# A change to a kernel

A Trainium2 kernel in raw Bass. Each change is traced through the code before it is run; then its result is given, and at the end why.

## The inputs

From the reference program:

~~~python
kernel_name = 'mk_flamingo_gated_d2_seqx_r8_9a86ac'
~~~

The reference program's inputs, by name, type and shape:

~~~text
x: float32 [4, 256, 256]
ctx_512: float32 [4, 256, 64]
g_xattn: float32 [2]
g_ffn: float32 [2]
L0_xattn_W0: float32 [8, 64, 32]
L0_xattn_a_self0: float32 [8, 32]
L0_xattn_a_neigh0: float32 [8, 32]
L0_xattn_b0: float32 [8, 32]
L0_xattn_W1: float32 [8, 256, 32]
L0_xattn_a_self1: float32 [8, 32]
L0_xattn_a_neigh1: float32 [8, 32]
L0_xattn_b1: float32 [8, 32]
L0_ffn_gate_w: float32 [704, 256]
L0_ffn_up_w: float32 [704, 256]
L0_ffn_down_w: float32 [256, 704]
L0_ffn_gate_s: float32 [704]
L0_ffn_up_s: float32 [704]
L0_ffn_down_s: float32 [256]
L1_xattn_Wq: float32 [64, 64]
L1_xattn_Wk: float32 [64, 64]
L1_xattn_gamma_raw: float32 []
L1_ffn_gate_w: float32 [8, 256]
L1_ffn_w1: float32 [8, 512, 256]
L1_ffn_w2: float32 [8, 256, 512]
L1_ffn_w3: float32 [8, 512, 256]
~~~

## The kernel

This version passes the check below. Parts that the changes do not touch are left out, as marked.

~~~python
from contextlib import ExitStack
import concourse.bass as bass
from concourse import mybir
F32, I32, U32, BF16 = mybir.dt.float32, mybir.dt.int32, mybir.dt.uint32, mybir.dt.bfloat16
ALU = mybir.AluOpType
ACT = mybir.ActivationFunctionType
AX = mybir.AxisListType
P = 128
B, N, C = 4, 256, 256
T = B * N // P
D = 64
H, FO = 8, 32
# ... lines 13 to 25 left out
HT = T // 2
# ... lines 27 to 36 left out
def build(nc, x_in, ctx_in, ctxT_in, g_xattn, g_ffn, gamma, w0_in, w0T_in, b0_in, w1_in, w1T_in, a_in, b1_in,
          gw_in, uw_in, dw_in, gs_in, us_in, ds_in, wq_in, wk_in, rg_in, e1_in, e3_in, e2_in,
          out, force_general=False):
    xn3_dram = nc.dram_tensor("xn3_rows", [B * N, C], F32, kind="Internal").ap()
    ctx = ExitStack()
    with ctx:
# ... lines 43 to 46 left out
        PS = ctx.enter_context(nc.psum_tensor("PS", [P, 8, 512], F32))
        ident = sb("ident", [P, P])
        ones = sb("ones", [P, P])
        before = sb("before", [P, P])
# ... lines 51 to 56 left out
        x = sb("x", [P, T, C])
# ... lines 58 to 62 left out
        b1 = sb("b1", [P, C])
# ... lines 64 to 71 left out
        dw = e2[:, 5 * 1024:5 * 1024 + IT * C].rearrange("p (k n) -> p k n", k=IT)
# ... lines 73 to 76 left out
        dsr = sb("dsr", [P, C])
# ... lines 78 to 90 left out
        zb = sb("zb", [P, HT * C])
        zc = sb("zc", [P, HT * C])
        xn = sb("xn", [P, HT, C])
# ... lines 94 to 103 left out
        a2 = sb("a2", [P, T, N])
# ... lines 105 to 126 left out
        gmin = sb("gmin", [P, 2, 2])
        flag = sb("flag", [P, 3], I32)
# ... lines 129 to 136 left out
        gout = feat[0][:, 2:4, 0:C]
# ... lines 138 to 177 left out
        xg = [zc[:, q * C:(q + 1) * C] for q in range(2)]
        hh = [hT[:, q, :] for q in range(2)]
        hhT = [hT[:, 2 + q, :] for q in range(2)]
        yv = [hT[:, 4, q * C:(q + 1) * C] for q in range(2)]
        xgT = [hT[:, 5, q * C:(q + 1) * C].rearrange("p (k n) -> p k n", k=2) for q in range(2)]
# ... lines 183 to 202 left out
        sim_copied = sem("sim_copied")
# ... lines 204 to 213 left out
        a2T_done = sem("a2T_done")
# ... lines 215 to 235 left out
        bad_counted = sem("bad_counted")
        flag_ready = sem("flag_ready")
# ... lines 238 to 241 left out
        ffn_g_done = sem("ffn_g_done")
        ffn_u_done = sem("ffn_u_done")
        ffn_tanh = sem("ffn_tanh")
        ffn_h_ready = sem("ffn_h_ready")
        down_done = sem("down_done")
        down_read = sem("down_read")
        rows_stored = sem("rows_stored")
        out_stored = sem("out_stored")
        scores_done = sem("scores_done")
        scores_read = sem("scores_read")
        d_ready = sem("d_ready")
        ek_ready = sem("ek_ready")
        onehots_ready = sem("onehots_ready")
        count_done = sem("count_done")
        rank_done = sem("rank_done")
        rh_ready = sem("rh_ready")
        ph_ready = sem("ph_ready")
        eoff_ready = sem("eoff_ready")
        blocks_ready = sem("blocks_ready")
        list_done = sem("list_done")
        list_ready = sem("list_ready")
        coef_ready = sem("coef_ready")
        gidx_set = sem("gidx_set")
        gathered = [sem(f"gathered{q}") for q in range(2)]
        xgT_done = sem("xgT_done")
        xgT_copied = sem("xgT_copied")
        up1_done = sem("up1_done")
        up3_done = sem("up3_done")
        silu_tanh = sem("silu_tanh")
        w_ready = sem("w_ready")
        gated = sem("gated")
        hhT_done = sem("hhT_done")
        hhT_copied = sem("hhT_copied")
        y_done = sem("y_done")
        y_scaled = sem("y_scaled")
        sidx_set = sem("sidx_set")
# ... lines 278 to 284 stand in the diff
                     ("graph_hidden", 0), ("hidden_elu", 0), ("sims", 0), ("graph_hot", 1), ("spread", 0),
                     ("logits", 0),
                     ("scales", 0), ("graph_first", 1), ("count", 0), ("graph_feat", 0), ("move", 1),
                     ("graph_hidden", 1), ("hidden_elu", 1), ("count", 1), ("graph_out", 0),
# ... lines 289 to 301 stand in the diff
        order = lambda names: {stage: n for n, stage in enumerate(s for s in SCHEDULE if s[0] in names)}
        LN = order(("pick", "norm_ffn", "attn_stats", "moe_stats"))
        XT = order(("turn_ffn", "turn_moe"))
        HEAD_STEPS = 12
        PRE_STEPS, MID_STEPS, POST_STEPS = 3, 7, 5
        BATCH_STEPS = PRE_STEPS + MID_STEPS + POST_STEPS + 2 * H * HEAD_STEPS
        def pairs_in_use(engine):
            engine.wait_ge(blocks_ready, 1)
            return engine.value_load(blocks[0:1, 1:2], min_val=PAIRS_MIN, max_val=PAIRS_MAX)
        block = ctx.enter_context(nc.Block())
        @block.sync
        def _(sp):
            xv = x_in.rearrange("(t p) c -> p t c", p=P)
            sp.dma_start(x[:, 0:HT, :], xv[:, 0:HT, :]).then_inc(x_loaded[0], 16)
            sp.dma_start(ctxT[:, :], ctxT_in).then_inc(qk_loaded, 16)
            sp.dma_start(ctx_s[:, :, :], ctx_in.rearrange("(t p) d -> p t d", p=P)).then_inc(ctx_loaded, 16)
            sp.dma_start(w0x[:, 0:H * FO], w0_in).then_inc(gat_loaded, 16)
            sp.dma_start(w1x[:, :, 0:H * FO], w1_in.rearrange("(k p) n -> p k n", p=P)).then_inc(gat_loaded, 16)
            sp.dma_start(b0[:, :], b0_in).then_inc(gat_loaded, 16)
            sp.dma_start(b1[:, :], rows(b1_in)).then_inc(gat_loaded, 16)
            sp.dma_start(x[:, HT:T, :], xv[:, HT:T, :]).then_inc(x_loaded[1], 16)
            full = INTER // P
            for w, src in ((gw, gw_in), (uw, uw_in)):
                sp.dma_start(w[:, :, :], src.rearrange("(k p) n -> p k n", p=P)).then_inc(ffn_loaded, 16)
            for v, src in ((gs, gs_in), (us, us_in)):
                sp.dma_start(v[:, :], src).then_inc(ffn_loaded, 16)
            sp.dma_start(dw[:, 0:full, :], dw_in[0:full * P, :].rearrange("(k p) n -> p k n", p=P))\
              .then_inc(ffn_loaded, 16)
            sp.dma_start(dw[0:INTER - full * P, full, :], dw_in[full * P:INTER, :]).then_inc(ffn_loaded, 16)
            sp.dma_start(dsr[:, :], rows(ds_in)).then_inc(ffn_loaded, 16)
            sp.dma_start(rg[:, :, :], rg_in.rearrange("(k p) n -> p k n", p=P)).then_inc(router_loaded, 16)
            def load_expert(e):
                for w, src in ((e1, e1_in), (e3, e3_in), (e2, e2_in)):
                    sp.dma_start(w[:, e * 1024:(e + 1) * 1024], src[e]).then_inc(experts_loaded, 16)
# ... lines 336 to 354 left out
        def _(pool):
            done = [0]
            def own(ins):
                done[0] += 1
                ins.then_inc(pool_done, 1)
                pool.wait_ge(pool_done, done[0])
            pool.memset(ones[:, :], 1.0).then_inc(consts, 1)
            pool.memset(nhalf[:, :], -0.5).then_inc(consts, 1)
            pool.memset(one8[:, :], 1.0).then_inc(consts, 1)
            own(pool.memset(ident[:, :], 0.0))
            pool.affine_select(out=ident[:, :], in_=ident[:, :], compare_op=ALU.not_equal, fill=1.0,
# ... lines 366 to 369 left out
            small = dict(allow_small_or_imprecise_dtypes=True)
# ... lines 371 to 378 left out
            pool.memset(zc[:, 0:2 * C], 0.0).then_inc(consts, 1)
# ... lines 380 to 382 left out
            for (name, i), n in LN.items():
                if (name, i) == ("norm_ffn", 0):
# ... lines 385 to 387 left out
                first, tiles = (PARTS[i][0] % HT, PARTS[i][1]) if name in ("attn_stats", "moe_stats") else (0, HT)
# ... lines 389 to 399 left out
            def scatter(j, q):
# ... lines 401 to 404 left out
                pool.indirect_dma_start(
                    out=out, out_offset=bass.IndirectOffsetOnAxis(ap=sidx[q][:, 0:1], axis=0),
                    in_=yv[q], in_offset=None,
                    bounds_check=bound, oob_is_err=False, compute_op=ALU.add).then_inc(scattered[q], 16)
# ... lines 409 to 439 left out
        def _(act):
# ... lines 441 to 472 left out
            def count(n):
                act.wait_ge(guess_ready, n + 1)
                for t in range(T):
                    ins = act.activation(a2[:, t, :], sim[:, t, :], ACT.Sign, bias=bar[:, n, t:t + 1],
                                         accum_out=signs[:, t:t + 1])
                ins.then_inc(row_counted, 1)
            def sigmoids(h):
                act.wait_ge(row_counted, 2)
                act.activation(a2[:, :, :], sim[:, :, :], ACT.Tanh, scale=0.5).then_inc(act_done, 1)
                act.wait_ge(act_done, 1)
                act.activation(a2[:, :, :], a2[:, :, :], copy, bias=1.0).then_inc(sig_ready, 1)
# ... lines 484 to 497 left out
            def graph_feat(h):
# ... lines 499 to 518 left out
            def graph_check(h):
                act.wait_ge(flag_ready, h + 1)
                r = act.value_load(flag[0:1, h:h + 1], min_val=0, max_val=1)
                with act.If(r):
                    general_path(h)
            def turn_ffn(h):
                act.wait_ge(xnT_done, XT["turn_ffn", h] + 1)
                act.activation(xnT[:, h, :, :], PS[:, 6:8, :], copy).then_inc(xnT_copied, 1)
            def turn_moe(p):
                t, n = PARTS[p]
                bank, at = TURN_BANK[p], (t % HT) * P
                act.wait_ge(xnT_done, XT["turn_moe", p] + 1)
                act.wait_ge(ffn_u_done, IT * (t // HT + 1))
                act.activation(xnT[:, t // HT, :, at:at + n * P], PS[:, bank:bank + 2, 0:n * P], copy)\
                   .then_inc(xnT_copied, 1)
            def ffn_up(h, it):
# ... lines 535 to 543 left out
            steps = dict(queries=queries, sims=sims, count=count, logits=logits, sigmoids=sigmoids, graph_hot=graph_hot, graph_first=graph_first,
                         graph_hidden=graph_hidden, graph_feat=graph_feat, graph_out=graph_out,
                         graph_check=graph_check, turn_ffn=turn_ffn, ffn_up=ffn_up, turn_moe=turn_moe)
            for name, *at in SCHEDULE:
                if name in steps:
                    steps[name](*at)
# ... lines 550 to 563 left out
            def scale_y(j, q):
                act.wait_ge(y_done, j + 1)
                act.wait_ge(coef_ready, 1)
                act.activation(yv[q], PS[:, 6 + q, 0:C], copy,
# ... lines 568 to 592 left out
        def _(dve):
            done = [0]
            def own(ins):
                done[0] += 1
                ins.then_inc(dve_done, 1)
                dve.wait_ge(dve_done, done[0])
# ... lines 599 to 604 left out
            def stats(src, tiles=HT, at=0):
# ... lines 606 to 611 left out
                dve.tensor_scalar(veps[:, at:at + tiles], mv[:, at:at + tiles, 1], EPS, None, ALU.add)\
# ... lines 613 to 616 left out
            FILL = {("norm_ffn", 0): 2, ("graph_elu", 1): 1, ("norm_ffn", 1): 1, ("ffn_up", 0, 0): 1,
                    ("ffn_up", 0, 1): 1, ("ffn_up", 0, 2): 1, ("ffn_up", 0, 3): 1, ("ffn_up", 0, 4): 9}
            def half(t, h):
                return t[:, h * HT:(h + 1) * HT, :]
            def spread(h):
# ... lines 622 to 632 left out
            def move(n):
                dve.wait_ge(row_counted, n)
                own(dve.tensor_scalar(step[:, :], signs[:, :], 0.5 / SLOPES[n - 1],
                                      (N / 2 - AIM) / SLOPES[n - 1], ALU.mult, ALU.add))
# ... lines 637 to 639 left out
            def below():
                own(dve.tensor_scalar(guess[:, :], guess[:, :], -1.0, None, ALU.mult))
                for t in range(0, T, 2):
                    pair = ((0, t), (1, t + 1))
                    for q, i in pair:
                        ins = dve.tensor_scalar(work[:, q, :], sim[:, i, :], guess[:, i:i + 1], 0.0, ALU.is_ge, ALU.add,
# ... lines 646 to 648 left out
                    for q, i in pair:
                        n = mark(dve.scalar_tensor_tensor(out=work[:, q, :], in0=work[:, q, :], scalar=-HUGE,
                                                          in1=sim[:, i, :], op0=ALU.mult, op1=ALU.add))
# ... lines 652 to 664 left out
                own(dve.tensor_scalar(above[:, :], above[:, :], -1.0, float(TOPK - 1), ALU.mult, ALU.add))
                own(dve.tensor_tensor(which[:, :, :], iota_16[:, :].unsqueeze(1).to_broadcast([P, T, 16]),
                                      above[:, :].unsqueeze(2).to_broadcast([P, T, 16]), ALU.is_equal))
                own(dve.tensor_reduce(found[:, 0, :], which[:, :, :], AX.X, ALU.add))
                own(dve.tensor_tensor(which[:, :, :], which[:, :, :], top16[:, :, :], ALU.mult))
                own(dve.tensor_reduce(bar[:, 3, :], which[:, :, :], AX.X, ALU.add))
                own(dve.tensor_reduce(found[:, 1, 0:1], found[:, 0, :], AX.X, ALU.min))
                dve.tensor_scalar(found[:, 1, 1:2], found[:, 1, 0:1], -1.0, 1.0 if not force_general else 2.0,
                                  ALU.mult, ALU.add).then_inc(found_ready, 1)
# ... lines 674 to 697 left out
            def keep(h):
                if h == 0:
                    search(STEPS)
                    dve.wait_ge(lost_counted, 1)
                    dve.tensor_scalar(flag[:, 2:3], PS[:, 6, 0:1], 1.0, None, ALU.min).then_inc(lost_ready, 1)
                    dve.wait_ge(lost_ready, 1)
                    with dve.If(dve.value_load(flag[0:1, 2:3], min_val=0, max_val=1)):
                        search_in_full()
                    dve.wait_ge(sig_ready, 1)
                for t in range(h * HT, (h + 1) * HT):
                    dve.scalar_tensor_tensor(out=a2[:, t, :], in0=sim[:, t, :], scalar=bar[:, 3, t:t + 1],
                                             in1=a2[:, t, :], op0=ALU.is_ge, op1=ALU.mult).then_inc(a2_ready, 1)
            def pick(h):
# ... lines 711 to 713 left out
                stats(half(x, h))
                deviations(LN["pick", h])
# ... lines 716 to 730 left out
                own(dve.tensor_scalar(lead[:, 0, :], lead[:, 0, :], ULPS, LEAD, ALU.mult, ALU.add))
                own(dve.tensor_tensor(good[:, h, 0:HT], lead[:, 1, :], lead[:, 0, :], ALU.is_gt))
            def scales(h):
                dve.wait_ge(gates_tanh, 1)
                own(dve.tensor_scalar(cc[:, 0:1], tg[:, 4:5], 0.5, 0.5, ALU.mult, ALU.add))
                own(dve.tensor_scalar(cc[:, 1:2], cc[:, 0:1], -1.0, 1.0, ALU.mult, ALU.add))
# ... lines 737 to 742 left out
            def hidden_elu(h):
                dve.wait_ge(h0_exp, h + 1)
                own(dve.tensor_scalar(z[h][:, :], z[h][:, :], 1.0, 1.0, ALU.min, ALU.subtract))
                for k in range(2):
                    ins = dve.scalar_tensor_tensor(out=h0T[h][:, k, :], in0=PS[:, BANK[h] + k, :],
                                                   scalar=b0[:, k:k + 1], in1=z[h][:, k * HN:(k + 1) * HN], op0=ALU.add, op1=ALU.max)
                ins.then_inc(h0_ready, 1)
            def graph_feat(h):
# ... lines 751 to 753 left out
                own(dve.scalar_tensor_tensor(out=gsm[:, 0:n].rearrange("p (t n) -> p t n", t=HT),
                                             in0=half(st0, h), scalar=-1.0, in1=half(st0, h),
# ... lines 756 to 760 left out
                own(dve.tensor_reduce(gmin[:, h, 0:1], good[:, h, :], AX.X, ALU.min))
                dve.tensor_scalar(gmin[:, h, 1:2], gmin[:, h, 0:1], -1.0, 1.0 if not force_general else 2.0,
                                  ALU.mult, ALU.add).then_inc(good_ready, 1)
# ... lines 764 to 768 left out
            def add_graph(h):
                xh = half(xr, h).rearrange("p t c -> p (t c)")
                dve.scalar_tensor_tensor(out=xh, in0=z[h][:, :], scalar=tg[:, 0:1], in1=xh,
                                         op0=ALU.mult, op1=ALU.add).then_inc(graph_over, 1)
                dve.wait_ge(graph_over, h + 1)
            def general_path(h):
# ... lines 775 to 778 left out
                def heads(start, at, b):
                    with dve.Fori(0, H) as hd:
                        k = start + hd * HEAD_STEPS + at
                        dve.wait_ge(g, k)
                        for m in range(2):
                            ins = dve.tensor_scalar(gD[:, m, :], ident[:, :],
# ... lines 785 to 787 left out
                        for m in range(2):
                            ins = dve.tensor_scalar(gEa[:, m, :], PS[:, 6, 0:N],
                                                    gfeat[:, m, bass.ds(hd + H * FO, 1)], None, ALU.add)
# ... lines 791 to 795 left out
                        dve.tensor_tensor(gEb[:, :, :].rearrange("p a b -> p (a b)"),
                                          gEb[:, :, :].rearrange("p a b -> p (a b)"),
                                          mask[h].rearrange("p a b -> p (a b)")[:, bass.ds(b * (2 * N), 2 * N)],
                                          ALU.add).then_inc(g, 1)
# ... lines 800 to 810 left out
                with dve.Fori(0, 2) as b:
                    start = b * BATCH_STEPS + 1
                    dve.wait_ge(g, start)
                    dve.tensor_copy(gctxT[:, :], ctxT[:, bass.ds(b * N + h * HN, N)]).then_inc(g, 1)
                    dve.wait_ge(g, start + 2)
                    dve.tensor_copy(gfeat[:, :, :], PS[:, 6:8, 0:WX]).then_inc(g, 1)
                    heads(start, PRE_STEPS, b)
                    k = start + (PRE_STEPS + H * HEAD_STEPS)
                    dve.wait_ge(g, k + 1)
                    for m in range(2):
                        ins = dve.tensor_scalar(gEa[:, m, :], PS[:, 6, m * N:(m + 1) * N], b0[:, m:m + 1], 0.0,
                                                ALU.add, ALU.min)
                    ins.then_inc(g, 1)
                    dve.wait_ge(g, k + 3)
                    dve.tensor_scalar(gEa[:, :, :], gEb[:, :, :], -1.0, None, ALU.add).then_inc(g, 1)
                    dve.wait_ge(g, k + 4)
                    for m in range(2):
                        ins = dve.scalar_tensor_tensor(out=gout[:, m, :], in0=PS[:, 6, m * N:(m + 1) * N],
                                                       scalar=b0[:, m:m + 1], in1=gEa[:, m, :],
                                                       op0=ALU.add, op1=ALU.max)
                    ins.then_inc(g, 1)
                    dve.wait_ge(g, k + 6)
                    dve.tensor_copy(gfeat[:, :, :], PS[:, 6:8, 0:WX]).then_inc(g, 1)
                    heads(start, PRE_STEPS + H * HEAD_STEPS + MID_STEPS, b)
                    k = start + (PRE_STEPS + 2 * H * HEAD_STEPS + MID_STEPS)
                    dve.wait_ge(g, k)
                    dve.tensor_tensor(gout[:, :, :], gout[:, :, :], b1[:, :].unsqueeze(1).to_broadcast([P, 2, C]),
                                      ALU.add).then_inc(g, 1)
                    dve.wait_ge(g, k + 1)
                    dve.tensor_scalar(gEa[:, :, :], gout[:, :, :], 0.0, None, ALU.min).then_inc(g, 1)
                    dve.wait_ge(g, k + 3)
                    dve.tensor_scalar(gEa[:, :, :], gEb[:, :, :], -1.0, None, ALU.add).then_inc(g, 1)
                    dve.wait_ge(g, k + 4)
                    dve.tensor_tensor(z[h][:, bass.ds(b * (2 * C), 2 * C)].rearrange("p (a c) -> p a c", a=2),
                                      gEa[:, :, :], gout[:, :, :], ALU.max).then_inc(g, 1)
                dve.wait_ge(g, 1 + 2 * BATCH_STEPS)
            def graph_check(h):
                dve.wait_ge(bad_counted, h + 1)
                dve.tensor_scalar(flag[:, h:h + 1], PS[:, 3, 0:1], 1.0, None, ALU.min).then_inc(flag_ready, 1)
                dve.wait_ge(flag_ready, h + 1)
                r = dve.value_load(flag[0:1, h:h + 1], min_val=0, max_val=1)
                with dve.If(r):
                    general_path(h)
                add_graph(h)
            def normalise(t, tiles):
                for i in range(t % HT, t % HT + tiles):
                    ins = dve.tensor_scalar(xn[:, i, :], xr[:, t - t % HT + i, :], mv[:, i, 0:1], rstd[:, i:i + 1],
                                            ALU.subtract, ALU.mult)
                return ins
            def norm_ffn(h):
                if h == 1:
                    dve.wait_ge(xnT_done, 1)
                stats(half(xr, h))
                deviations(LN["norm_ffn", h])
                normalise(h * HT, HT).then_inc(xn_ready, 1)
            def ffn_up(h, it):
                n = h * IT + it
                M = min(P, INTER - it * P)
                dve.wait_ge(ffn_tanh, n + 1)
                own(dve.scalar_tensor_tensor(out=wbuf[0:M, n % 2, :], in0=th[0:M, n % 2, :], scalar=1.0,
                                             in1=PS[0:M, n % 2, :], op0=ALU.add, op1=ALU.mult))
                dve.wait_ge(ffn_u_done, n + 1)
                if h == 1:
                    dve.wait_ge(down_done, 1)
                dve.scalar_tensor_tensor(out=hT[0:M, it, :], in0=wbuf[0:M, n % 2, :], scalar=cgu[0:M, it:it + 1],
                                         in1=PS[0:M, 2 + n % 2, :], op0=ALU.mult, op1=ALU.mult)\
                   .then_inc(ffn_h_ready, 1)
# ... lines 878 to 884 stand in the diff
                                  PS[:, bank:bank + n // 2, :].rearrange("p b (t c) -> p (b t) c", t=2),
                                  dsr[:, :].unsqueeze(1).to_broadcast([P, n, C]), ALU.mult).then_inc(down_read, 1)
                dve.wait_ge(down_read, p + 1)
                own(dve.tensor_tensor(xp, xp, y, ALU.add))
# ... lines 889 to 894 stand in the diff
                cols = slice(t % HT, t % HT + n)
                own(dve.tensor_scalar(rs[:, 0, 0:n], rstd[:, cols], cc[:, 2:3], None, ALU.mult))
                dve.scalar_tensor_tensor(out=rs[:, 1, 0:n], in0=mv[:, cols, 0], scalar=-1.0, in1=rs[:, 0, 0:n],
                                         op0=ALU.mult, op1=ALU.mult)
                own(dve.tensor_scalar(rs[:, 2, 0:n], rs[:, 0, 0:n], 1.0, None, ALU.add))
                for i in range(n):
# ... lines 901 to 910 stand in the diff
            def moe_stats(p):
                t, n = PARTS[p]
                stats(xr[:, t:t + n, :], n, t % HT)
            def norm_moe(p):
                t, n = PARTS[p]
                if p == 0:
                    dve.wait_ge(xnT_done, XT["turn_ffn", 1] + 1)
                else:
                    dve.wait_ge(rows_stored, 16)
                    dve.wait_ge(xnT_done, XT["turn_moe", 0] + 1)
                deviations(LN["moe_stats", p])
                normalise(t, n).then_inc(xn_ready, 1)
            def choices(p):
                t0, n = PARTS[p]
                dve.wait_ge(scores_done, p + 1)
                dve.tensor_copy(sc[:, t0:t0 + n, :], PS[:, TURN_BANK[p], 0:n * E].rearrange("p (t e) -> p t e", t=n))\
                   .then_inc(scores_read, 1)
                dve.wait_ge(scores_read, p + 1)
                for t in range(t0, t0 + n):
                    ins = dve.max(out=mx8[:, t, :], in_=sc[:, t, :])
                own(ins)
# ... lines 932 to 938 stand in the diff
            for stage in SCHEDULE:
                name, *at = stage
                if name in steps:
                    steps[name](*at)
                search(FILL.get(stage, 0))
            own(dve.tensor_copy(idxf[:, :, :], ix8[:, :, 0:2]))
            by_choice = lambda ap: ap.rearrange("p t k -> p k t").unsqueeze(3).to_broadcast([P, 2, T, E])
            flat4 = lambda a: a[:, :, :, :].rearrange("p k t e -> p (k t e)")
            both = lambda a: a.unsqueeze(1).to_broadcast([P, 2, T, E])
            for k in range(2):
                ins = dve.tensor_tensor(O[:, k], iota_e[:, :].unsqueeze(1).to_broadcast([P, T, E]),
                                        idxf[:, :, k].unsqueeze(2).to_broadcast([P, T, E]), ALU.is_equal)
            own(ins)
            dve.tensor_tensor(Os[:, :, :].rearrange("p e t -> p t e"), O[:, 0], O[:, 1], ALU.add)\
               .then_inc(onehots_ready, 1)
            for k in range(2):
                ins = dve.tensor_tensor(Dk[:, k], mx8[:, :, k].unsqueeze(2).to_broadcast([P, T, E]), sc[:, :, :],
                                        ALU.subtract)
            own(ins)
            dve.tensor_scalar(flat4(Dk), flat4(Dk), 0.0, None, ALU.max).then_inc(d_ready, 1)
            dve.wait_ge(d_ready, 1)
            own(dve.tensor_scalar(second[:, :, :], O[:, 0], 0.5, None, ALU.is_lt))
            dve.wait_ge(count_done, 1)
            own(dve.tensor_tensor_scan(run[:, :, :].rearrange("p e t -> p (e t)"),
                                       same_e[:, :, :].rearrange("p e t -> p (e t)"),
                                       PS[:, 4, 0:E * T], 0.0, ALU.mult, ALU.add))
            own(dve.tensor_tensor(nb[:, :, :], run[:, :, T - 1].unsqueeze(2).to_broadcast([P, E, E]),
                                  iota_q[:, :].unsqueeze(1).to_broadcast([P, E, E]), ALU.is_gt))
            own(dve.tensor_reduce(nblk[:, :], nb[:, :, :], AX.X, ALU.add))
            own(dve.tensor_tensor_scan(incl[:, :], one8[:, :], nblk[:, :], 0.0, ALU.mult, ALU.add))
            own(dve.tensor_tensor(base[:, :], incl[:, :], nblk[:, :], ALU.subtract))
            own(dve.tensor_tensor(run[:, :, :].rearrange("p e t -> p (e t)"),
                                  run[:, :, :].rearrange("p e t -> p (e t)"), PS[:, 4, 0:E * T], ALU.subtract))
            own(dve.scalar_tensor_tensor(out=run[:, :, :], in0=base[:, :].unsqueeze(2).to_broadcast([P, E, T]),
                                         scalar=float(P), in1=run[:, :, :], op0=ALU.mult, op1=ALU.add))
            dve.wait_ge(rank_done, 1)
            own(dve.tensor_tensor(run[:, :, :].rearrange("p e t -> p (e t)"),
                                  run[:, :, :].rearrange("p e t -> p (e t)"), PS[:, 5, 0:E * T], ALU.add))
# ... lines 977 to 979 left out
            own(dve.tensor_reduce(slf[:, :], O[:, :, :, :].rearrange("p k t e -> p (k t) e"), AX.X, ALU.add))
# ... lines 981 to 998 left out
            own(dve.tensor_tensor(lst[:, :], lst[:, :], tokens[:, :], ALU.add))
            dve.tensor_tensor(idsu[:, :], lst[:, :], PS[:, 6, NL:2 * NL], ALU.add).then_inc(list_ready, 1)
            own(dve.tensor_tensor(ecmp[:, :, :], iota_b[:, :].unsqueeze(2).to_broadcast([P, NL, E]),
                                  incl[:, :].unsqueeze(1).to_broadcast([P, NL, E]), ALU.is_ge))
            own(dve.tensor_reduce(eblk[:, :], ecmp[:, :, :], AX.X, ALU.add))
# ... lines 1004 to 1018 left out
            own(dve.tensor_reduce(mk[:, :], Ek[:, :, :, :].rearrange("p k t e -> p (k t) e"), AX.X, ALU.add))
            own(dve.reciprocal(mk[:, :], mk[:, :]))
            own(dve.tensor_scalar(mk[:, :], mk[:, :], tg[:, 3:4], 0.5, ALU.mult, ALU.mult))
            own(dve.tensor_copy(parts[:, 0, :], mk[:, :]))
            own(dve.tensor_tensor(rest[:, :], mk[:, :], parts[:, 0, :], ALU.subtract))
            own(dve.tensor_copy(parts[:, 1, :], rest[:, :]))
            own(dve.tensor_tensor(parts[:, 2, :], rest[:, :], parts[:, 1, :], ALU.subtract))
            for n in range(3):
                ins = dve.tensor_tensor(RH[:, 3 + n], RH[:, 0], parts[:, n, :].unsqueeze(2).to_broadcast([P, 2 * T, NL]),
                                        ALU.mult)
            ins.then_inc(rh_ready, 1)
            dve.wait_ge(list_done, 2)
            own(dve.tensor_copy(coef[:, :], PS[:, 7, 0:NL]))
            for n in range(1, 3):
                ins = dve.tensor_tensor(coef[:, :], coef[:, :], PS[:, 7, n * NL:(n + 1) * NL], ALU.add)
                if n == 1:
                    own(ins)
            ins.then_inc(coef_ready, 1)
            def gate(j, me):
                dve.wait_ge(silu_tanh, j + 1)
                dve.scalar_tensor_tensor(out=wbuf[:, me, :], in0=th[:, me, :], scalar=1.0, in1=PS[:, me, :],
                                         op0=ALU.add, op1=ALU.mult).then_inc(w_ready, 1)
                dve.wait_ge(w_ready, j + 1)
                dve.wait_ge(up3_done, j + 1)
                dve.tensor_tensor(hh[me], wbuf[:, me, :], PS[:, 2 + me, :], ALU.mult).then_inc(gated, 1)
            gate(0, 0)
            def pair(i, first=False):
                for q in range(2):
                    j = i * 2 + (1 + q)
                    if q or not first:
                        dve.wait_ge(hhT_done, j - 1)
                    gate(j, (q + 1) % 2)
            pair(0, first=True)
            with dve.Fori(1, pairs_in_use(dve)) as i:
# ... lines 1053 to 1058 stand in the diff
                    for q in range(2):
                        pe.matmul(PS[0:D, 2 * n + q, :], w[:, :], ctxT[:, q * 512:(q + 1) * 512],
                                  start=True, stop=True).then_inc(qk_done, 1)
            def sims(h):
                pe.wait_ge(qk_copied, 4)
                for t in range(T):
                    b = t // 2
                    mm = pe.matmul(PS[:, t // 2, (t % 2) * N:(t % 2 + 1) * N],
                                   th[0:D, t // HT, (t % HT) * P:(t % HT + 1) * P],
                                   hT[0:D, b // 2, (b % 2) * N:(b % 2 + 1) * N], start=True, stop=True)
                    if t % 2:
                        mm.then_inc(sim_done, 1)
            def logits(h):
                pe.wait_ge(logits_loaded, 48)
                pe.wait_ge(sim_copied, 2)
                for k in range(2):
                    pe.matmul(PS[0:D, 0, 0:2 * H], w0T[:, k, :], avec[:, 0, k, :], start=(k == 0), stop=(k == 1))
                for f in range(2):
                    for k in range(2):
                        mm = pe.matmul(PS[:, 0, (f + 1) * 2 * H:(f + 2) * 2 * H], w1T[:, k, f * P:(f + 1) * P],
                                       avec[:, 1, k, :], start=(k == 0), stop=(k == 1))
                mm.then_inc(wa_done, 1)
                pe.wait_ge(wa_copied, 1)
                for t in range(T):
                    mm = pe.matmul(PS[:, 1, t * 2 * H:(t + 1) * 2 * H], ctxT[:, t * P:(t + 1) * P],
                                   w0x[:, H * FO:WX], start=True, stop=True)
                mm.then_inc(st0_done, 1)
            def graph_hot(h):
                for b in range(2):
                    pe.wait_ge(hot_ready, HT * h + 2 * b + 2)
                    for m in range(2):
                        for n in range(2):
                            mm = pe.transpose(PS[:, BANK[h] + b, m * 256 + n * P:m * 256 + (n + 1) * P],
                                              hot[h][:, 2 * b + n, m * P:(m + 1) * P], ident[:, :])
# ... lines 1093 to 1107 left out
            def graph_feat(h):
# ... lines 1109 to 1116 left out
            def graph_out(h):
                pe.wait_ge(feat_copied, HT * (h + 1))
                for i in range(HT):
# ... lines 1120 to 1124 left out
                    mm = pe.matmul(PS[:, BANK[h] + b, n * 256:(n + 1) * 256], ones[0:1, :], b1[0:1, :],
                                   start=False, stop=True)
                mm.then_inc(out1_done, 1)
            def general_path(h):
                g = general[h]
                def heads(start, at):
                    with pe.Fori(0, H) as hd:
                        k = start + hd * HEAD_STEPS + at
                        pe.wait_ge(g, k + 1)
                        for m in range(2):
                            mm = pe.matmul(PS[:, 6, m * P:(m + 1) * P], ones[:, :], gD[:, m, :], start=True, stop=True)
                        mm.then_inc(g, 1)
                        pe.wait_ge(g, k + 8)
                        for m in range(2):
                            for n in range(2):
                                mm = pe.transpose(PS[:, 7, m * 256 + n * P:m * 256 + (n + 1) * P],
                                                  gEa[:, n, m * P:(m + 1) * P], ident[:, :])
                        mm.then_inc(g, 1)
                        pe.wait_ge(g, k + 10)
                        for n in range(2):
                            for m in range(2):
                                mm = pe.matmul(PS[:, 6, n * FO:(n + 1) * FO], gEb[:, m, n * P:(n + 1) * P],
                                               gfeat[:, m, bass.ds(hd * FO, FO)], start=(m == 0), stop=(m == 1))
                        mm.then_inc(g, 1)
                with pe.Fori(0, 2) as b:
                    start = b * BATCH_STEPS + 1
                    pe.wait_ge(g, start + 1)
                    for m in range(2):
                        mm = pe.matmul(PS[:, 6 + m, 0:WX], gctxT[:, m * P:(m + 1) * P], w0x[:, :],
                                       start=True, stop=True)
                    mm.then_inc(g, 1)
                    heads(start, PRE_STEPS)
                    k = start + (PRE_STEPS + H * HEAD_STEPS)
                    pe.wait_ge(g, k)
                    for m in range(2):
                        for n in range(2):
                            mm = pe.transpose(PS[:, 6, m * 256 + n * P:m * 256 + (n + 1) * P],
                                              gout[:, n, m * P:(m + 1) * P], ident[:, :])
                    mm.then_inc(g, 1)
                    pe.wait_ge(g, k + 5)
                    for m in range(2):
                        for kk in range(2):
                            mm = pe.matmul(PS[:, 6 + m, 0:WX], gout[:, kk, m * P:(m + 1) * P], w1x[:, kk, :],
                                           start=(kk == 0), stop=(kk == 1))
                    mm.then_inc(g, 1)
                    heads(start, PRE_STEPS + H * HEAD_STEPS + MID_STEPS)
                pe.wait_ge(g, 1 + 2 * BATCH_STEPS)
            def graph_check(h):
                pe.wait_ge(good_ready, h + 1)
                pe.wait_ge(sim_copied, 4)
                pe.matmul(PS[:, 3, 0:1], ones[:, :], gmin[:, h, 1:2], start=True, stop=True).then_inc(bad_counted, 1)
                if h == 1:
                    pe.wait_ge(xnT_copied, 1)
                pe.wait_ge(flag_ready, h + 1)
                r = pe.value_load(flag[0:1, h:h + 1], min_val=0, max_val=1)
                with pe.If(r):
                    general_path(h)
            def turn_tokens(n, bank, at, tiles):
                pe.wait_ge(xn_ready, n + 1)
                for i in range(tiles):
                    for k in range(2):
                        mm = pe.transpose(PS[:, bank + k, i * P:(i + 1) * P], xn[:, at + i, k * P:(k + 1) * P],
# ... lines 1187 to 1192 stand in the diff
            def ffn_up(h, it):
                n = h * IT + it
                M = min(P, INTER - it * P)
                if n >= 2:
                    pe.wait_ge(ffn_h_ready, n - 1)
                if it == 0:
                    pe.wait_ge(xnT_copied, XT["turn_ffn", h] + 1)
                for w, bank, ready in ((gw, n % 2, ffn_g_done), (uw, 2 + n % 2, ffn_u_done)):
                    for k in range(2):
                        mm = pe.matmul(PS[0:M, bank, :], w[:, k, it * P:it * P + M], xnT[:, h, k, :],
                                       start=(k == 0), stop=(k == 1))
                    mm.then_inc(ready, 1)
            def ffn_down(p):
                t, n = PARTS[p]
                pe.wait_ge(ffn_h_ready, IT * (t // HT + 1))
                if p == 1:
                    pe.wait_ge(down_read, 1)
                for i in range(t % HT, t % HT + n):
                    for it in range(IT):
                        K = min(P, INTER - it * P)
                        mm = pe.matmul(PS[:, 4 + i // 2, (i % 2) * 256:(i % 2 + 1) * 256],
                                       hT[0:K, it, i * P:(i + 1) * P], dw[0:K, it, :],
                                       start=(it == 0), stop=(it == IT - 1))
                mm.then_inc(down_done, 1)
            def lost(h):
                pe.wait_ge(xnT_copied, XT["turn_ffn", 1] + 1)
                pe.wait_ge(found_ready, 1)
                pe.matmul(PS[:, 6, 0:1], ones[:, :], found[:, 1, 1:2], start=True, stop=True).then_inc(lost_counted, 1)
            def kept(h):
                pe.wait_ge(xnT_copied, XT["turn_ffn", 1] + 1)
                if h == 1:
# ... lines 1224 to 1237 stand in the diff
                turn_tokens(XT["turn_moe", p], TURN_BANK[p], t % HT, n)
            def router(p):
                t, n = PARTS[p]
                pe.wait_ge(xnT_copied, XT["turn_moe", p] + 1)
                pe.wait_ge(router_loaded, 16)
                for i in range(n):
                    at = (t % HT + i) * P
                    for k in range(2):
# ... lines 1246 to 1254 stand in the diff
                         turn_moe=turn_moe, router=router)
            pe.wait_ge(consts, CONSTS)
            open_clock_gate(WARM_UP)
            for name, *at in SCHEDULE:
                if name in steps:
                    steps[name](*at)
            pe.wait_ge(onehots_ready, 1)
            pe.wait_ge(down_read, len(PARTS))
            Os_flat = Os[:, :, :].rearrange("p e t -> p (e t)")
            pe.matmul(PS[:, 4, 0:E * T], ones[:, :], Os_flat, start=True, stop=True).then_inc(count_done, 1)
            pe.matmul(PS[:, 5, 0:E * T], before[:, :], Os_flat, start=True, stop=True).then_inc(rank_done, 1)
            def block_list(v, first, n_cols):
                pe.wait_ge(rh_ready, v + 1)
                for n in range(2 * T):
                    if n % 4 == 0:
                        pe.wait_ge(ph_ready, n // 4 + 1)
                    mm = pe.matmul(PS[:, 6 + v, 0:n_cols * NL].rearrange("p (a b) -> p a b", a=n_cols),
                                   places[:, n, :], RH[:, first:first + n_cols, n, :],
                                   start=(n == 0), stop=(n == 2 * T - 1))
                mm.then_inc(list_done, 1)
            block_list(0, 1, 2)
            def turn_x(j, q):
                for k in range(2):
                    mm = pe.transpose(PS[:, 4, q * 256 + k * P:q * 256 + (k + 1) * P], xg[q][:, k * P:(k + 1) * P],
                                      ident[:, :])
                mm.then_inc(xgT_done, 1)
            def up(w, bank, q, at, ready):
                for k in range(2):
                    mm = pe.matmul(PS[:, bank + q, :], xgT[q][:, k, :], w[:, bass.ds(at + k * F, F)],
                                   start=(k == 0), stop=(k == 1))
                mm.then_inc(ready, 1)
            def turn_h(j, q):
                pe.wait_ge(gated, j + 1)
                for k in range(4):
                    mm = pe.transpose(PS[:, 5, k * P:(k + 1) * P], hh[q][:, k * P:(k + 1) * P], ident[:, :])
                mm.then_inc(hhT_done, 1)
            def down(j, q, at):
                pe.wait_ge(hhT_copied, j + 1)
                for k in range(4):
                    mm = pe.matmul(PS[:, 6 + q, 0:C], hhT[q][:, k * P:(k + 1) * P],
                                   e2[:, bass.ds(at + k * C, C)], start=(k == 0), stop=(k == 3))
# ... lines 1296 to 1341 left out
def kernel(**inputs):
# ... lines 1343 to 1358 left out
    arrays = {
        "x_in": i["x"].reshape(B * N, C),
# ... lines 1361 to 1366 left out
        "w1_in": i["L0_xattn_W1"].transpose(1, 0, 2).reshape(C, H * FO),
        "w1T_in": i["L0_xattn_W1"].transpose(0, 2, 1).reshape(H * FO, C),
# ... lines 1369 to 1379 left out
    args.append(nc.dram_tensor(_OUT, [B * N, C], F32, kind="ExternalOutput").ap())
    build(nc, *args)
    r = run(nc, [arrays], core_ids=[0])
    return r.results[0][_OUT].reshape(B, N, C)
~~~

## The check

Each version is built for the chip and then run in the instruction-level simulator with its race detector on. The run must end, and the outputs must be finite and agree with the reference within bounds. A version can fail by a data race, a semaphore race, a deadlock, NaN or inf, wrong values, a read of memory that it has not written, or a refusal by the build. The simulator fills memory that was never written with NaN and refuses most reads of bytes that still belong to an earlier tile.

## Change 1, to the kernel above

~~~diff
--- before.py
+++ after.py
@@ -278,7 +278,7 @@
         scattered = [sem(f"scattered{q}") for q in range(2)]
         CONSTS = 15
         BANK = (6, 4)
-        WARM_UP = 12
+        WARM_UP, WARM_UP_FFN = 12, 10
         PARTS = ((0, HT), (HT, HT // 2), (HT + HT // 2, HT // 2))
         TURN_BANK = (6, 0, 2)
         SCHEDULE = ([("queries", 0), ("pick", 0), ("graph_hot", 0), ("pick", 1), ("graph_first", 0),
@@ -289,13 +289,14 @@
                      ("graph_feat", 1), ("graph_elu", 0), ("move", 2), ("graph_out", 1),
                      ("sigmoids", 0),
                      ("graph_check", 0), ("norm_ffn", 0), ("turn_ffn", 0), ("graph_elu", 1)]
-                    + [("ffn_up", 0, 0), ("graph_check", 1), ("norm_ffn", 1), ("ffn_up", 0, 1), ("ffn_up", 0, 2),
-                       ("turn_ffn", 1), ("ffn_up", 0, 3), ("ffn_up", 0, 4), ("ffn_up", 0, 5), ("lost", 0),
+                    + [("ffn_up", 0, 0), ("ffn_up", 0, 1), ("graph_check", 1), ("ffn_up", 0, 2), ("norm_ffn", 1),
+                       ("ffn_up", 0, 3), ("ffn_up", 0, 4), ("turn_ffn", 1), ("ffn_up", 0, 5), ("lost", 0),
                        ("keep", 0), ("keep", 1)]
-                    + [("ffn_down", 0), ("attn_stats", 0), ("ffn_up", 1, 0), ("kept", 0), ("attn", 0),
+                    + [("ffn_down", 0), ("kept", 0), ("attn_stats", 0), ("ffn_up", 1, 0), ("attn", 0),
                        ("moe_stats", 0), ("ffn_up", 1, 1), ("norm_moe", 0), ("ffn_up", 1, 2), ("turn_moe", 0),
-                       ("ffn_up", 1, 3), ("router", 0), ("ffn_up", 1, 4), ("choices", 0), ("ffn_up", 1, 5)]
-                    + [("ffn_down", 1), ("attn_stats", 1), ("kept", 1), ("ffn_down", 2), ("attn_stats", 2), ("attn", 1),
+                       ("ffn_up", 1, 3), ("router", 0), ("ffn_up", 1, 4), ("choices", 0), ("ffn_up", 1, 5),
+                       ("kept", 1)]
+                    + [("ffn_down", 1), ("attn_stats", 1), ("ffn_down", 2), ("attn_stats", 2), ("attn", 1),
                        ("moe_stats", 1), ("attn", 2), ("moe_stats", 2), ("norm_moe", 1), ("turn_moe", 1),
                        ("norm_moe", 2), ("turn_moe", 2), ("router", 1), ("router", 2), ("choices", 1),
                        ("choices", 2)])
@@ -878,7 +879,7 @@
             def ffn_down(p):
                 t, n = PARTS[p]
                 bank = 4 + (t % HT) // 2
-                y = z[t // HT][:, 0:n * C]
+                y = z[0][:, 0:n * C]
                 xp = xr[:, t:t + n, :].rearrange("p t c -> p (t c)")
                 dve.wait_ge(down_done, p + 1)
                 dve.tensor_tensor(y.rearrange("p (t c) -> p t c", t=n),
@@ -889,6 +890,10 @@
             def attn_stats(p):
                 t, n = PARTS[p]
                 stats(xr[:, t:t + n, :], n, t % HT)
+            def kept(h):
+                dve.wait_ge(a2T_done, h + 1)
+                own(dve.tensor_tensor(z[1][:, :], half(a2, h).rearrange("p t c -> p (t c)"),
+                                      PS[:, 6:8, :].rearrange("p b c -> p (b c)"), ALU.add))
             def attn(p):
                 t, n = PARTS[p]
                 deviations(LN["attn_stats", p])
@@ -901,10 +906,8 @@
                     ins = dve.tensor_scalar(xr[:, t + i, :], xr[:, t + i, :], rs[:, 2, i:i + 1],
                                             rs[:, 1, i:i + 1], ALU.mult, ALU.add)
                 own(ins)
-                dve.wait_ge(a2T_done, t // HT + 1)
                 xp = xr[:, t:t + n, :].rearrange("p t c -> p (t c)")
-                bank = 6 + (t % HT) // 2
-                dve.scalar_tensor_tensor(out=xp, in0=PS[:, bank:bank + n // 2, :].rearrange("p b c -> p (b c)"),
+                dve.scalar_tensor_tensor(out=xp, in0=z[1][:, (t % HT) * C:(t % HT + n) * C],
                                          scalar=cc[:, 3:4], in1=xp, op0=ALU.mult, op1=ALU.add)\
                    .then_inc(x3_ready, 1)
                 dve.wait_ge(x3_ready, p + 1)
@@ -932,7 +935,7 @@
                 for t in range(t0, t0 + n):
                     ins = dve.max_index(out=ix8[:, t, :], in_max=mx8[:, t, :], in_values=sc[:, t, :])
                 own(ins)
-            steps = dict(pick=pick, spread=spread, move=move, keep=keep, scales=scales, hidden_elu=hidden_elu, graph_feat=graph_feat,
+            steps = dict(pick=pick, spread=spread, move=move, keep=keep, kept=kept, scales=scales, hidden_elu=hidden_elu, graph_feat=graph_feat,
                          graph_elu=graph_elu, graph_check=graph_check, norm_ffn=norm_ffn, ffn_up=ffn_up,
                          ffn_down=ffn_down, attn_stats=attn_stats, attn=attn, moe_stats=moe_stats, norm_moe=norm_moe,
                          choices=choices)
@@ -1053,6 +1056,9 @@
                 pair(i)
         @block.tensor
         def _(pe):
+            def open_clock_gate(n):
+                for _ in range(n):
+                    pe.matmul(PS[:, 7, 0:P], ones[:, :], ident[:, :], start=True, stop=True)
             def queries(h):
                 pe.wait_ge(qk_loaded, 48)
                 for n, w in ((0, wq), (1, wk)):
@@ -1187,6 +1193,8 @@
                                           ident[:, :])
                 mm.then_inc(xnT_done, 1)
             def turn_ffn(h):
+                if h == 0:
+                    open_clock_gate(WARM_UP_FFN)
                 turn_tokens(XT["turn_ffn", h], 6, 0, HT)
                 if h == 0:
                     pe.wait_ge(ffn_loaded, 16 * 7)
@@ -1224,14 +1232,10 @@
                     pe.wait_ge(scores_read, 1)
                 pe.wait_ge(a2_ready, HT * (h + 1))
                 for b in range(2):
-                    pe.matmul(PS[:, 6 + b, :], ident[:, :],
-                              a2[:, h * HT + 2 * b:h * HT + 2 * b + 2, :].rearrange("p t n -> p (t n)"),
-                              start=True, stop=False, skip_group_check=True)
                     for m in range(2):
                         for n in range(2):
-                            mm = pe.matmul(PS[:, 6 + b, m * 256 + n * P:m * 256 + (n + 1) * P],
-                                           a2[:, h * HT + 2 * b + n, m * P:(m + 1) * P], ident[:, :],
-                                           start=False, stop=(m == 1 and n == 1), skip_group_check=True)
+                            mm = pe.transpose(PS[:, 6 + b, m * 256 + n * P:m * 256 + (n + 1) * P],
+                                              a2[:, h * HT + 2 * b + n, m * P:(m + 1) * P], ident[:, :])
                 mm.then_inc(a2T_done, 1)
             def turn_moe(p):
                 t, n = PARTS[p]
@@ -1246,9 +1250,6 @@
                         mm = pe.matmul(PS[:, TURN_BANK[p], i * E:(i + 1) * E], xnT[:, t // HT, k, at:at + P],
                                        rg[:, k, :], start=(k == 0), stop=(k == 1))
                 mm.then_inc(scores_done, 1)
-            def open_clock_gate(n):
-                for _ in range(n):
-                    pe.matmul(PS[:, 7, 0:P], ones[:, :], ident[:, :], start=True, stop=True)
             steps = dict(queries=queries, sims=sims, logits=logits, graph_hot=graph_hot, graph_first=graph_first,
                          graph_hidden=graph_hidden, graph_feat=graph_feat, graph_out=graph_out,
                          graph_check=graph_check, turn_ffn=turn_ffn, ffn_up=ffn_up, ffn_down=ffn_down, lost=lost, kept=kept,
~~~

### Trace

1. The hunks, in order.
 - Constants: `WARM_UP, WARM_UP_FFN = 12, 10`.
 - SCHEDULE: `("ffn_up", 0, 1)` moves before `("graph_check", 1)`. `norm_ffn 1` goes after `ffn_up 0,2`, and `turn_ffn 1` after `ffn_up 0,4`. `kept 0` moves before `attn_stats 0`, and `kept 1` before `ffn_down 1`.
 - DVE `ffn_down`: `y` is always in `z[0]`.
 - New DVE `kept(h)`: waits `a2T_done`, reads a2 and PSUM banks 6 and 7, writes `z[1]`.
 - DVE `attn`: the wait on `a2T_done` leaves and in0 becomes `z[1]`.
 - The DVE steps dict gains `kept`.
 - PE `open_clock_gate` is defined earlier, and `turn_ffn(0)` calls it with 10 (bank 7).
 - PE `kept`: the identity matmuls and accumulation become plain transposes into banks 6 and 7.

2. Warm-up on bank 7. Does it overwrite something still being read? PE order is `graph_out 1`, `graph_check 0`, `turn_ffn 0`. `graph_check(0)` on PE waits `flag_ready` 1, which DVE raises after its `graph_elu(0)` in queue order. The Trainium skill's TensorE and PSUM pages give VectorE a strict FIFO. BANK[0] = 6 covers banks 6 and 7, and the DVE stage of half 0 precedes that flag. The body of `graph_elu` is left out, so an ACT read there is only inferred to precede it. Afterwards `turn_tokens(…, 6, 0, HT)` writes 4 tiles of 128 = 512 columns in both banks, so no warm-up value remains for the `PS[:, 6:8, :]` copy. `ones` and `ident` are covered by `pe.wait_ge(consts, CONSTS)`. Nothing in the printed lines objects.

3. Attention values through `z[1]`. Shapes: `z[1]` is written as [P, 1024], a2 half is 4 x 256 = 1024, and banks 6:8 give 2 x 512 = 1024. One PSUM input and one SBUF input is legal for VectorE. The transposes place block (m, n) at m*256 + n*128 of bank 6 + b, as the removed matmuls did, and the sum a2 + a2T is now made on DVE. The a2 bytes were written by DVE `keep`; PE waits `a2_ready` HT*(h+1) before raising `a2T_done`, so DVE's wait covers its own writes.

4. Reuse of `z[1]`. `kept(0)` writes it after `add_graph(1)`, which ends with `dve.wait_ge(graph_over, h + 1)`. `attn(0)` reads columns 0:1024 and waits `x3_ready` 1 before `kept(1)` writes. `attn(1)` reads 0:512 and `attn(2)` reads 512:1024, matching (t % HT) = 0 and 2. `y` in `z[0]`: `ffn_down(1)` follows a finished `ffn_down(0)`, whose last op is owned. No overlap.

5. Banks 6 and 7 after `kept`. `turn_moe(0)` on PE waits `xn_ready`, raised by DVE `norm_moe(0)` after the owned `kept(0)` read. PE `kept(1)` waits `scores_read` 1, raised by `choices(0)`; PE `router(0)` had waited for ACT's copy of the turned tiles. In DVE order `choices(0)` precedes `kept(1)`, so no cycle forms: DVE waits `a2T_done` 2, PE waits `scores_read` 1, and the latter comes first.

6. The move of `ffn_up(0, 1)` ahead of `graph_check(1)`. Banks by hand, from `for w, bank, ready in ((gw, n % 2, ffn_g_done), (uw, 2 + n % 2, ffn_u_done))`:
 - n = 0: g in bank 0, u in bank 2.
 - n = 1: g in bank 1, u in bank 3.
 - n = 2: g in bank 0, u in bank 2, after `ffn_h_ready` 1.
 `graph_check(h)` on PE runs `pe.matmul(PS[:, 3, 0:1], ones[:, :], gmin[:, h, 1:2], …)`, also bank 3.

7. Does PE wait for DVE's read of bank 3 before that matmul? PE queue after the change: `ffn_up(0,0)`, `ffn_up(0,1)` writes bank 3 columns 0:512 and raises `ffn_u_done` to 2, then `graph_check(1)`. Its waits before the matmul are `good_ready` >= 2 and `sim_copied` >= 4. `good_ready` 2 is raised in DVE `graph_feat(1)`, scheduled well before `graph_check(0)`. `sim_copied` 4 was already needed by PE's `graph_check(0)`. Both are met. `pe.wait_ge(xnT_copied, 1)` and the `flag_ready` wait stand after the matmul. Nothing waits for `ffn_h_ready` 2.

8. The other side: DVE `ffn_up(0,1)` waits `ffn_tanh` 2, writes wbuf, waits `ffn_u_done` 2, then reads `PS[0:M, 2 + n % 2, :]`, which is bank 3 with all 512 columns. PE's next matmul writes column 0 of bank 3 on all 128 partitions with only already-met waits between. DVE has the tanh, an owned op and a 512-column read still to go. No semaphore orders the read before the write, or the reverse.

9. Did the old order avoid this? There PE ran only n = 0 (banks 0 and 2) before `graph_check(1)`, and `ffn_up(0,1)` came after the `flag_ready` 2 wait, which followed DVE's read of `PS[:, 3, 0:1]`. The swap takes that ordering away. In the new order the count likely lands in column 0 of the u result too, giving hT column 0 of tile 1 a wrong value for one token.

10. Remaining moves, briefly. `norm_ffn(1)` waits `xnT_done` 1, and `turn_ffn(1)` waits `xn_ready` 2 from it; PE reaches `turn_ffn(1)` after n = 4, DVE reaches `norm_ffn(1)` after n = 2. No deadlock. Whether the general path's scratch overlaps `hT[:, 1]` is set in lines left out.

11. Forecast: the unordered pair on bank 3, column 0, between PE's `graph_check(1)` matmul and DVE's `ffn_up(0,1)` read exists on every schedule and comes before any output comparison. Wrong values would be the second consequence. The `z[1]` route and the warm-up hold on the printed lines. A data race is expected.

Verdict before the run: it fails with a data race (chance of passing: 4 in 100).

### Result

The version failed with a data race.

~~~text
PsumBankConflict: PSUM bank conflict (core 0): DVE READ(PS) and the earlier PE WRITE(PS) both use PSUM bank 3, partitions 0-31, and nothing orders them: the earlier instruction is PE instruction #134 and engine DVE is only synchronized with PE instructions through #133.
Prior Instruction I-2517 :  PE Matmult wait:S[sim_copied]>=4 out=[dt.float32@PS_set+1536:[[4096, 128], [1, 1]]] in=[dt.float32@gmin_set+3:[[4, 128], [1, 1]], dt.float32@ones_set:[[128, 128], [1, 128]]] start_tensor_calc=True stop_tensor_calc=True tile_size=(128, 128) tile_position=(0, 0)  update:S[bad_counted]++1
Current Instruction I-1175 : DVE TensorScalarPtr wait:S[ffn_u_done]>=2 out=[dt.float32@hT_set+512:[[3072, 128], [1, 512]]] in=[dt.float32@wbuf_set+512:[[1024, 128], [1, 512]], dt.float32@cgu_set+1:[[6, 128], [1, 1]], dt.float32@PS_set+1536:[[4096, 128], [1, 512]]] op0=AluOpType.mult reverse0=False op1=AluOpType.mult reverse1=False apply_transpose=False is_tensor_scalar_addr=False is_scalar_tensor_tensor=True is_tensor_tensor_scan=False negate_second_output=False  update:S[ffn_h_ready]++1
~~~

## Trying a fix

Steps 6 to 8 found this. The prior write is PE #134, the `gmin` matmul at PS+1536, bank 3 column 0; DVE, synchronized through #133, reads that bank's 512 columns after `ffn_u_done` 2. PE must wait for `ffn_h_ready` 2, the increment carried by that read, before `graph_check(1)` writes.

~~~diff
--- before.py
+++ after.py
@@ -1179,4 +1179,6 @@
                 pe.wait_ge(good_ready, h + 1)
                 pe.wait_ge(sim_copied, 4)
+                if h == 1:
+                    pe.wait_ge(ffn_h_ready, 2)
                 pe.matmul(PS[:, 3, 0:1], ones[:, :], gmin[:, h, 1:2], start=True, stop=True).then_inc(bad_counted, 1)
                 if h == 1:
~~~

The wait puts the count after DVE's read of bank 3. DVE runs `ffn_up(0,0)` and `ffn_up(0,1)` before its own `graph_check(1)`, and their matmuls are already issued, so no cycle forms. The third increment needs PE's later `ffn_up(0,2)`. PE's `flag_ready` wait protects the flag read before n = 3 writes bank 3. Remaining risk is a hidden fault in left-out lines: aliases of `z[1]`, general-path scratch, or an ACT read of bank 7 beside the warm-up. Chance of passing: 87 in 100.

The patched version passed the check.

The run confirms that this wait orders the pair in the simulator; the patched version was not run on a chip. The patch cures the fault and keeps the schedule swap, giving up the count matmul's overlap with DVE's `ffn_up(0,1)`. The cause's "PE must wait" is too strong: counting in bank 7 behind `pe.wait_ge(xnT_copied, 1)` is another place to mend by the printed lines, if DVE reads the count there too; it was not run. The left-out aliases were not tested alone.

## Why change 1 failed

A PSUM result stays exposed until its reader has finished, so the next PE write to the same bank and quadrant that the reader has not waited for must be ordered after that read, for example by a wait on the reader's increment or on that of a later compute instruction of the reader's engine. Before the change, the `flag_ready` wait stood ahead of `ffn_up(0, 1)` and supplied the order. The PSUM page of the Trainium skill adds that overlapping accesses to one bank and quadrant raise `PSUM_COLLISION`. A chip would also be harmed without overlap: a count landing first replaces column 0 of u.

The trace in hindsight. The forecast was right, by the real cause. Steps 6 to 8 decided it, and they hold. Step 2 rested on an inference about the body of `graph_elu`, which is left out, and step 10 left the general path's scratch open. The patched version keeps the warm-up and the `z[1]` route, so its pass settles those doubts as far as the simulator's run exercised them; whether the general path ran is not shown. Step 9's wrong value in hT column 0 was never observed, since the checker stopped first.

To carry over. When a schedule swap moves a matmul stage ahead of another that shares a PSUM bank, list which waits precede the second stage's matmul. A wait placed after it, such as `flag_ready` here, does not protect a pending VectorE read of the first stage's result.
